# A change to a kernel

A Trainium2 kernel in raw Bass. Each change is traced through the code before it is run; then its result is given, and at the end why.

## The inputs

From the reference program:

~~~python
kernel_name = 'mk_xattn_ffn_d2_seqx_r8_87a907'
~~~

The reference program's inputs, by name, type and shape:

~~~text
x: float32 [16, 128, 128]
ctx_1024: float32 [16, 128, 128]
L0_xattn_Wq: float32 [128, 128]
L0_xattn_bq: float32 [128]
L0_xattn_Wk: float32 [128, 128]
L0_xattn_bk: float32 [128]
L0_xattn_Wv: float32 [128, 128]
L0_xattn_bv: float32 [128]
L0_xattn_Wo: float32 [128, 128]
L0_xattn_bo: float32 [128]
L0_ffn_gate_w: float32 [128, 8]
L0_ffn_gate_b: float32 [8]
L0_ffn_w1: float32 [8, 128, 512]
L0_ffn_b1: float32 [8, 512]
L0_ffn_w2: float32 [8, 512, 128]
L0_ffn_b2: float32 [8, 128]
L0_ffn_ws1: float32 [128, 512]
L0_ffn_bs1: float32 [512]
L0_ffn_ws2: float32 [512, 128]
L0_ffn_bs2: float32 [128]
L1_xattn_Wq: float32 [128, 1024]
L1_xattn_Wk: float32 [128, 1024]
L1_xattn_Wv: float32 [128, 1024]
L1_xattn_Wo: float32 [1024, 128]
L1_xattn_bo: float32 [128]
L1_ffn_Wg: float32 [8, 128]
L1_ffn_W1: float32 [8, 352, 128]
L1_ffn_W2: float32 [8, 352, 128]
L1_ffn_W3: float32 [8, 128, 352]
~~~

## The kernel

This version passes the check below. Parts that the changes do not touch are left out, as marked.

~~~python
from contextlib import ExitStack
import numpy as np
import concourse.bass as bass
from concourse import mybir
F32 = mybir.dt.float32
F32R = mybir.dt.float32r
U32 = mybir.dt.uint32
ALU = mybir.AluOpType
ACT = mybir.ActivationFunctionType
AX_X = mybir.AxisListType.X
B, S, D = 16, 128, 128
TOK = B * S
H = 16
HD0, HD1 = 8, 64
INNER1 = H * HD1
E = 8
HID0, HID1 = 512, 352
E0 = E + 1
EPS = 1e-5
GROUP = 512
NGROUP = TOK // GROUP
BPG = GROUP // S
QUADS = H // 4
UNITS = QUADS * BPG
SCALE0 = 1.0 / (D / H) ** 0.5
SCALE1 = HD1 ** -0.5
JOBS0 = HID0 // 128
JOBS1 = -(-HID1 // 128)
RING = 4
SLOTS = 6
def span(start, size):
    return slice(start, start + size) if isinstance(start, int) else bass.ds(start, size)
def until(eng, sem, value):
    if not isinstance(value, int) or value > 0:
        eng.wait_ge(sem, value)
def side_jobs(layer):
    at = {-1: [], NGROUP * UNITS: []}
    for n in range(NGROUP * UNITS):
        g, u = divmod(n, UNITS)
        at[n] = []
        if layer == 0:
            if u >= 14 and g < NGROUP - 1:
                at[n].append(("V", BPG * (g + 1) + u - 14))
            if u <= 1 and g:
                at[n].append(("V", BPG * g + u + 2))
        elif 1 <= n < NGROUP * UNITS - 3:
            at[n].append(("V", n + 3))
        if g and 1 <= u <= BPG:
            at[n].append(("O", BPG * (g - 1) + u - 1))
    at[-1] = [("V", b) for b in range(BPG)]
    at[NGROUP * UNITS] = [("O", BPG * (NGROUP - 1) + b) for b in range(BPG)]
    return at
def build(nc, a, out):
    c_dram = nc.dram_tensor("gates_by_expert", [2, E, TOK], F32, kind="Internal").ap()
    with ExitStack() as ctx:
        def sb(name, shape, dt=F32, stack=ctx):
            return stack.enter_context(nc.sbuf_tensor(name, shape, dt))
        def sem(name):
            return ctx.enter_context(nc.semaphore(name))
        bank = [ctx.enter_context(nc.psum_tensor(f"bank{i}", [128, GROUP], F32)) for i in range(8)]
        x = sb("x", [128, TOK])
        xn = sb("xn", [128, TOK])
        xt = sb("xt", [128, TOK])
        xt_hi = sb("xt_hi", [128, TOK], F32R)
        xt_lo = sb("xt_lo", [128, TOK], F32R)
        ct = sb("ct", [128, TOK])
        ct_hi = sb("ct_hi", [128, TOK], F32R)
        ct_lo = sb("ct_lo", [128, TOK], F32R)
        y = sb("y", [128, TOK])
        ident = sb("ident", [128, 128])
        expert_no = sb("expert_no", [128, E * B])
# ... lines 72 to 109 left out
        dve_n = [0]
        def seq(ins):
            dve_n[0] += 1
            ins.then_inc(dve, 1)
            return dve_n[0]
        def norm_vector(v, n):
            for t in range(B):
# ... lines 117 to 121 left out
            var = meanvar[:, :].rearrange("p (t k) -> p t k", k=2)[:, :, 1]
            v.tensor_scalar(veps[:, :], var, EPS, None, ALU.add).then_inc(norm_in, 1)
            v.wait_ge(pow_done, n + 1)
            for t in range(B):
# ... lines 126 to 128 left out
            for g in range(NGROUP):
                cols = slice(g * GROUP, (g + 1) * GROUP)
                v.wait_ge(xt_copied, NGROUP * n + g + 1)
                k = seq(v.tensor_copy(xt_hi[:, cols], xt[:, cols]))
# ... lines 133 to 135 left out
        def norm_pool(p, n):
            p.wait_ge(norm_in, n + 1)
            p.tensor_tensor(rstd[:, :], veps[:, :], minus_half[:, :], ALU.pow).then_inc(pow_done, 1)
        def norm_tensor(pe, n):
            for g in range(NGROUP):
                if g >= 2:
                    pe.wait_ge(xt_copied, NGROUP * n + g - 1)
                for b in range(BPG):
                    t = g * BPG + b
                    pe.wait_ge(xn_ready, B * n + t + 1)
                    ins = pe.transpose(bank[g % 2][:, b * 128:(b + 1) * 128], xn[:, t * D:(t + 1) * D], ident[:, :])
                ins.then_inc(xt_ps, 1)
        def norm_scalar(act, n):
            for g in range(NGROUP):
                act.wait_ge(xt_ps, NGROUP * n + g + 1)
                act.activation(xt[:, g * GROUP:(g + 1) * GROUP], bank[g % 2][:, :], ACT.Copy).then_inc(xt_copied, 1)
        class Attention:
            def __init__(self, l, stack):
# ... lines 154 to 157 left out
                self.qk_ps, self.qk_copied = s("qk_ps"), s("qk_copied")
                self.side_ps, self.side_done = s("side_ps"), s("side_done")
                self.scored, self.maxed, self.exped = s("scored"), s("maxed"), s("exped")
                self.inverted, self.normed = s("inverted"), s("normed")
# ... lines 162 to 164 left out
                self.halved, self.k_rest, self.k_ready, self.q_ready = s("halved"), s("k_rest"), s("k_ready"), s("q_ready")
                self.cols = QUADS * 128 if l == 0 else INNER1
                b_ = lambda name, shape, dt=F32: sb(name + n, shape, dt, stack)
                self.names = ("q", "k") if l == 0 else ("q", "k", "v")
                self.raw = {w: b_("raw_" + w, [128, self.cols]) for w in self.names}
                self.hi = {w: b_("hi_" + w, [128, self.cols], F32R) for w in self.names}
                self.lo = {w: b_("lo_" + w, [128, self.cols], F32R) for w in self.names}
                self.p = [b_(f"p{i}_", [128, 512]) for i in range(SLOTS)]
                self.pt = [b_(f"pt{i}_", [128, 512]) for i in range(2)]
                if l == 0:
                    self.wv, self.wo = b_("wv", [128, D]), b_("wo", [128, QUADS * D])
                    self.bq, self.bk, self.bv = b_("bq", [128, QUADS]), b_("bk", [128, QUADS]), b_("bv", [128, D])
                    self.bqs = b_("bqs", [128, QUADS])
                    self.q = [b_(f"q{i}_", [128, GROUP], F32R) for i in range(2)]
                    self.k = [b_(f"k{i}_", [128, BPG * 4 * S], F32R) for i in range(2)]
                    self.full = {w: b_("full" + w, [128, GROUP]) for w in "qk"}
                    self.half = {w: b_("half" + w, [128, GROUP], F32R) for w in "qk"}
                    self.kst = b_("kst", [128, GROUP], F32R)
                    self.v = b_("v", [128, BPG * H * 32])
                    self.ot = b_("ot", [128, QUADS * GROUP])
                else:
                    self.wo = b_("wo", [128, 8 * D])
                    self.q = [b_(f"q{i}_", [128, 2 * GROUP]) for i in range(2)]
                    self.k = [b_(f"k{i}_", [128, 2 * BPG * 2 * S]) for i in range(2)]
                    self.v = [b_(f"v{i}_", [128, BPG * 256]) for i in range(2)]
                    self.ot = b_("ot", [128, 8 * GROUP])
                self.qk_jobs = 2 if l == 0 else 4
                self.side_at = side_jobs(l)
                self.side_place = {}
                for n_ in sorted(self.side_at):
                    for job in self.side_at[n_]:
                        self.side_place[job] = len(self.side_place)
                self.out_per = 4 if l == 0 else 2
            def qk_at(self, n):
                r, k = n % 4, n // 4
                at = [(k + 2, r)] if r < self.qk_jobs else []
                return [(b, j) for b, j in at if b < QUADS * NGROUP]
        NU = NGROUP * UNITS
        def three(pe, ps, w_hi, w_lo, m_hi, m_lo):
            pe.matmul(ps, w_lo, m_hi, start=True, stop=False)
            pe.matmul(ps, w_hi, m_lo, start=False, stop=False)
            return pe.matmul(ps, w_hi, m_hi, start=False, stop=True)
        def att_tensor(pe, A):
            l = A.l
            qk_bank, side_bank = bank[6], bank[7]
            def qk_job(block, job):
                g, quad = divmod(block, QUADS)
                until(pe, A.qk_copied, A.qk_jobs * block + job)
                if l == 0:
                    w, at = "kq"[job], quad * 128
                else:
                    w, at = "qk"[job // 2], (2 * quad + job % 2) * 128
                hi, lo = (xt_hi, xt_lo) if w == "q" else (ct_hi, ct_lo)
                m = slice(g * GROUP, (g + 1) * GROUP)
                three(pe, qk_bank[:, :], A.hi[w][:, at:at + 128], A.lo[w][:, at:at + 128],
                      hi[:, m], lo[:, m]).then_inc(A.qk_ps, 1)
            def side_job(name, item):
                until(pe, A.side_done, A.side_place[name, item])
                if name == "V" and l == 0:
                    t = item
                    ins = pe.matmul(side_bank[:, 0:D], ct[:, t * S:(t + 1) * S], A.wv[:, :], start=True, stop=True)
                elif name == "V":
                    g, u = divmod(item, UNITS)
                    quad, b = divmod(u, BPG)
                    t = g * BPG + b
                    c, w = slice(t * S, (t + 1) * S), slice(quad * 256, (quad + 1) * 256)
                    ins = three(pe, side_bank[:, 0:256], ct_hi[:, c], ct_lo[:, c], A.hi["v"][:, w], A.lo["v"][:, w])
                else:
                    g, b = divmod(item, BPG)
                    pe.wait_ge(A.out_copied, (g + 1) * UNITS // A.out_per - (1 if l and b < 2 else 0))
                    parts = QUADS if l == 0 else 8
                    for i in range(parts):
                        ins = pe.matmul(side_bank[:, 0:D], A.ot[:, i * GROUP + b * S:i * GROUP + (b + 1) * S],
                                        A.wo[:, i * D:(i + 1) * D], start=(i == 0), stop=(i == parts - 1))
                ins.then_inc(A.side_ps, 1)
            def score(n):
                block, b = divmod(n, BPG)
                q, k = A.q[block % 2], A.k[block % 2]
                ps = bank[n % 2]
                if l == 0:
                    pe.wait_ge(A.k_ready, block + 1)
                    pe.wait_ge(A.q_ready, block + 1)
                else:
                    pe.wait_ge(A.qk_copied, 4 * (block + 1))
                until(pe, A.exped, n - 1)
                if l == 0:
                    ins = pe.matmul(ps[:, :], q[:, b * S:(b + 1) * S], k[:, b * 512:(b + 1) * 512],
                                    start=True, stop=True)
                else:
                    for pair in range(2):
                        at = (pair * BPG + b) * 256
                        ins = pe.matmul(ps[:, pair * 256:(pair + 1) * 256],
                                        q[:, pair * GROUP + b * S:pair * GROUP + (b + 1) * S],
                                        k[:, at:at + 256], start=True, stop=True)
                ins.then_inc(A.scored, 1)
            def turn(n):
                pe.wait_ge(A.normed, n + 1)
                until(pe, A.turned_v if n % 2 else A.turned_a, n // 2)
                for j in range(4):
                    ins = pe.transpose(bank[2 + n % 2][:, j * 128:(j + 1) * 128],
                                       A.p[n % SLOTS][:, j * 128:(j + 1) * 128], ident[:, :])
                ins.then_inc(A.turned, 1)
            def weigh(n):
                block, b = divmod(n, BPG)
                quad = block % QUADS
                g = n // UNITS
                pe.wait_ge(A.turned_v if n % 2 else A.turned_a, n // 2 + 1)
                chunk = n // A.out_per
                ps = bank[4 + chunk % 2]
                if n % A.out_per == 0:
                    until(pe, A.out_copied, chunk - 1)
                v_item = BPG * g + b if l == 0 else n
                pe.wait_ge(A.side_done, A.side_place["V", v_item] + 1)
                pt = A.pt[n % 2]
                for j in range(4):
                    if l == 0:
                        at = (b * H + 4 * quad + j) * 32
                        ins = pe.matmul(ps[32 * j:32 * j + 32, b * 128:(b + 1) * 128], A.v[:, at:at + 32],
                                        pt[:, j * 128:(j + 1) * 128], start=True, stop=True)
                    else:
                        pair, half = divmod(j, 2)
                        at = b * 256 + j * 64
                        col = pair * 256 + (b % 2) * 128
                        ins = pe.matmul(ps[64 * half:64 * half + 64, col:col + 128],
                                        A.v[block % 2][:, at:at + 64],
                                        pt[:, j * 128:(j + 1) * 128], start=True, stop=True)
                ins.then_inc(A.weighed, 1)
            pe.wait_ge(A.w_split, len(A.names))
            pe.wait_ge(A.w_loaded, 16 * A.n_loads)
            for block in range(2):
                for job in range(A.qk_jobs):
                    qk_job(block, job)
                if block == 0:
                    for job in A.side_at[-1]:
                        side_job(*job)
            for n in range(4):
                score(n)
            for n in range(NU):
                if n + 4 < NU:
                    score(n + 4)
                turn(n)
                for job in A.qk_at(n):
                    qk_job(*job)
                for job in A.side_at[n]:
                    side_job(*job)
                if n:
                    weigh(n - 1)
            weigh(NU - 1)
            for job in A.side_at[NU]:
                side_job(*job)
        def att_scalar(act, A):
            l = A.l
            def exps(n):
                act.wait_ge(A.maxed, n + 1)
                until(act, A.turned, n - SLOTS + 1)
                until(act, A.inverted, n - SLOTS + 1)
                for j in range(4):
                    col = (n % SLOTS) * 4 + j
                    ins = act.activation(A.p[n % SLOTS][:, j * 128:(j + 1) * 128],
                                         bank[n % 2][:, j * 128:(j + 1) * 128], ACT.Exp,
                                         bias=negmax[:, col:col + 1], scale=1.0, accum_out=total[:, col:col + 1])
                ins.then_inc(A.exped, 1)
            def copy_out(n):
                act.wait_ge(A.turned, n + 1)
                until(act, A.weighed, n - 1)
                act.activation(A.pt[n % 2][:, :], bank[2 + n % 2][:, :], ACT.Copy).then_inc(A.turned_a, 1)
            def qk_copy(block, job):
                quad = block % QUADS
                act.wait_ge(A.qk_ps, A.qk_jobs * block + job + 1)
                if l == 0:
                    w = "kq"[job]
                    until(act, A.q_ready if w == "q" else A.k_rest, block)
                    act.activation(A.full[w][:, :], bank[6][:, :], ACT.Identity,
                                   bias=(A.bqs if w == "q" else A.bk)[:, quad:quad + 1],
                                   scale=SCALE0 if w == "q" else 1.0).then_inc(A.qk_copied, 1)
                    return
                until(act, A.scored, BPG * (block - 1))
                pair = job % 2
                if job < 2:
                    act.activation(A.q[block % 2][:, pair * GROUP:(pair + 1) * GROUP], bank[6][:, :], ACT.Copy,
                                   scale=SCALE1).then_inc(A.qk_copied, 1)
                    return
                k = A.k[block % 2][:, pair * 1024:(pair + 1) * 1024].rearrange("p (b h s) -> p b h s", b=BPG, h=2)
                ps = bank[6][:, :].rearrange("p (b s) -> p b s", b=BPG)
                if block < 2:
                    act.wait_ge(A.cleared, 1 + block)
                act.activation(k[0:64, :, 0, :], ps[0:64], ACT.Copy)
                act.activation(k[64:128, :, 1, :], ps[64:128], ACT.Copy).then_inc(A.qk_copied, 1)
            if l == 0:
                act.wait_ge(A.cleared, 2)
            for block in range(2):
                for job in range(A.qk_jobs):
                    qk_copy(block, job)
            for n in range(3):
                exps(n)
            for n in range(NU):
                if n + 3 < NU:
                    exps(n + 3)
                if n % 2 == 0:
                    copy_out(n)
                for job in A.qk_at(n):
                    qk_copy(*job)
        def att_pool(p, A):
            if A.l == 0:
                p.memset(A.v[:, :], 0.0).then_inc(A.cleared, 1)
            else:
                for i in range(2):
                    p.memset(A.k[i][:, :], 0.0).then_inc(A.cleared, 1)
            for w in A.names:
                p.wait_ge(A.w_loaded, 16 * A.n_loads)
                p.tensor_copy(A.hi[w][:, :], A.raw[w][:, :]).then_inc(pool_own, 1)
                pool_n[0] += 1
                p.wait_ge(pool_own, pool_n[0])
                p.tensor_tensor(A.lo[w][:, :], A.raw[w][:, :], A.hi[w][:, :].bitcast(F32),
                                ALU.subtract).then_inc(A.w_split, 1)
            def rest(block, job):
                w = "kq"[job]
                p.wait_ge(A.halved, 2 * block + job + 1)
                if w == "k":
                    until(p, A.k_ready, block)
                else:
                    until(p, A.scored, BPG * (block - 1))
                p.tensor_tensor((A.kst if w == "k" else A.q[block % 2])[:, :], A.full[w][:, :],
                                A.half[w][:, :].bitcast(F32), ALU.subtract
                                ).then_inc(A.k_rest if w == "k" else A.q_ready, 1)
            if A.l == 0:
                for block in range(2):
                    for job in range(2):
                        rest(block, job)
            for n in range(NU):
                s = (n % SLOTS) * 4
                p.wait_ge(A.inverted, n + 1)
                pr = A.p[n % SLOTS][:, :].rearrange("p (h s) -> p h s", h=4)
                p.tensor_tensor(pr, pr, rtotal[:, s:s + 4].rearrange("p (h o) -> p h o", o=1).to_broadcast([128, 4, 128]),
                                ALU.mult).then_inc(A.normed, 1)
                if A.l == 0 and n % 4 in (1, 2) and n // 4 + 2 < QUADS * NGROUP:
                    rest(n // 4 + 2, n % 4 - 1)
        def att_vector(v, A):
            l = A.l
            def row_max(n):
                v.wait_ge(A.scored, n + 1)
                until(v, A.exped, n - SLOTS + 1)
                s = (n % SLOTS) * 4
                v.tensor_reduce(negmax[:, s:s + 4], bank[n % 2][:, :].rearrange("p (h s) -> p h s", h=4),
                                AX_X, ALU.max, negate=True).then_inc(A.maxed, 1)
            def invert(n):
                v.wait_ge(A.exped, n + 1)
                until(v, A.normed, n - SLOTS + 1)
                s = (n % SLOTS) * 4
                v.reciprocal(rtotal[:, s:s + 4], total[:, s:s + 4]).then_inc(A.inverted, 1)
            def copy_out(n):
                v.wait_ge(A.turned, n + 1)
                until(v, A.weighed, n - 1)
                v.tensor_copy(A.pt[n % 2][:, :], bank[2 + n % 2][:, :]).then_inc(A.turned_v, 1)
            def out_copy(chunk):
                v.wait_ge(A.weighed, A.out_per * (chunk + 1))
                g, c = divmod(chunk, UNITS // A.out_per)
                if g:
                    batches = BPG if l == 0 or c % 2 else 2
                    if c < (1 if l == 0 else 2):
                        v.wait_ge(A.side_ps, A.side_place["O", BPG * (g - 1) + batches - 1] + 1)
                ps = bank[4 + chunk % 2]
                if l == 0:
                    v.tensor_copy(A.ot[:, c * GROUP:(c + 1) * GROUP], ps[:, :]).then_inc(A.out_copied, 1)
                else:
                    quad, half = divmod(c, 2)
                    o = A.ot[:, 2 * quad * GROUP:(2 * quad + 2) * GROUP].rearrange("p (i s) -> p i s", i=2)
                    v.tensor_copy(o[:, :, half * 256:(half + 1) * 256],
                                  ps[:, :].rearrange("p (i s) -> p i s", i=2)).then_inc(A.out_copied, 1)
            def half(block, job):
                w = "kq"[job]
                v.wait_ge(A.qk_copied, 2 * block + job + 1)
                until(v, A.q_ready if w == "q" else A.k_rest, block)
                low_rows = masks[:, 0:1] if w == "q" else masks[:, 1:2]
                v.tensor_scalar(A.half[w][:, :], A.full[w][:, :], low_rows, None, ALU.mult).then_inc(A.halved, 1)
            def head_keys(block, heads):
                v.wait_ge(A.k_rest, block + 1)
                until(v, A.scored, BPG * (block - 1))
                kk = A.k[block % 2][:, :].rearrange("p (b h s) -> p b h s", b=BPG, h=4)
                for j in heads:
                    ins = v.tensor_scalar(kk[:, :, j, :], A.kst[:, :].bitcast(F32).rearrange("p (b s) -> p b s", b=BPG),
                                          masks[:, 2 + j:3 + j], None, ALU.mult)
                if heads[-1] == 3:
                    ins.then_inc(A.k_ready, 1)
            def side(name, item):
                v.wait_ge(A.side_ps, A.side_place[name, item] + 1)
                if name == "V" and l == 0:
                    b = item % BPG
                    until(v, A.weighed, UNITS * (item // BPG) - BPG + b + 1 if item >= BPG else 0)
                    if item < BPG:
                        v.wait_ge(A.cleared, 1)
                    vv = A.v[:, b * 512:(b + 1) * 512].rearrange("p (h c) -> p h c", h=H)[:, :, 0:HD0]
                    v.tensor_tensor(vv, bank[7][:, 0:D].rearrange("p (h c) -> p h c", h=H),
                                    A.bv[:, :].rearrange("p (h c) -> p h c", h=H), ALU.add).then_inc(A.side_done, 1)
                elif name == "V":
                    block, b = divmod(item, BPG)
                    until(v, A.weighed, item - 8 + 1)
                    v.tensor_copy(A.v[block % 2][:, b * 256:(b + 1) * 256], bank[7][:, 0:256]).then_inc(A.side_done, 1)
                else:
                    t = item
                    xs = x[:, t * D:(t + 1) * D]
                    v.tensor_tensor(xs, bank[7][:, 0:D], xs, ALU.add).then_inc(A.side_done, 1)
            if l == 0:
                v.wait_ge(A.w_loaded, 16 * A.n_loads)
                v.tensor_scalar(A.bqs[:, :], A.bq[:, :], SCALE0, None, ALU.mult).then_inc(A.cleared, 1)
                for block in range(2):
                    for job in range(2):
                        half(block, job)
                    head_keys(block, (0, 1, 2, 3))
                    if block == 0:
                        for job in A.side_at[-1]:
                            side(*job)
            else:
                for job in A.side_at[-1]:
                    side(*job)
            for n in range(4):
                row_max(n)
            for n in range(2):
                invert(n)
            for n in range(NU + 1):
                if n + 2 < NU:
                    invert(n + 2)
                if n + 4 < NU:
                    row_max(n + 4)
                if n < NU and n % 2:
                    copy_out(n)
                if n == NU:
                    out_copy(n // A.out_per - 1)
                if l == 0 and n < NU and n // 4 + 2 < QUADS * NGROUP:
                    block, r = n // 4 + 2, n % 4
                    if r in (1, 2):
                        half(block, r - 1)
                    if r in (2, 3):
                        head_keys(block, (0, 1) if r == 2 else (2, 3))
                for job in A.side_at[n]:
                    side(*job)
                if 0 < n < NU and n % A.out_per == 0:
                    out_copy(n // A.out_per - 1)
            v.wait_ge(A.side_done, len(A.side_place))
            v.sem_inc(phase, 1)
        router = {n: sem("router_" + n) for n in ("logits", "max", "exp", "ready", "turned", "copied", "stored")}
        def route_tensor(pe, l):
            pe.wait_ge(xt_copied, NGROUP * (2 * l + 2))
            for t in range(B):
                ins = pe.matmul(bank[6][:, t * E:(t + 1) * E], xt[:, t * S:(t + 1) * S], gw[l][:, :],
                                start=True, stop=True)
            ins.then_inc(router["logits"], 1)
            pe.wait_ge(router["ready"], l + 1)
            pe.transpose(bank[7][:, 0:128], combine[:, :], ident[:, :]).then_inc(router["turned"], 1)
        def route_vector(v, l):
            v.wait_ge(router["logits"], l + 1)
            lg = logit[:, :].rearrange("p (t e) -> p t e", e=E)
            ps = bank[6][:, 0:B * E].rearrange("p (t e) -> p t e", e=E)
            if l == 0:
                gbb = gb[:, :].rearrange("p (o e) -> p o e", o=1).to_broadcast([128, B, E])
                k = seq(v.tensor_tensor(lg, ps, gbb, ALU.add))
            else:
                k = seq(v.tensor_copy(lg, ps))
            v.wait_ge(dve, k)
# ... lines 524 to 534 left out
            if l == 0:
# ... lines 536 to 538 left out
                v.wait_ge(router["exp"], 1)
                k = seq(v.tensor_scalar(gone[:, :], gexp[:, :], 1.0, None, ALU.add))
                v.wait_ge(dve, k)
                k = seq(v.reciprocal(w[:, :, 0], gone[:, :]))
# ... lines 543 to 555 left out
            v.wait_ge(dve, k)
            v.tensor_tensor(combine[:, :], hot1[:, :], hot2[:, :], ALU.add).then_inc(router["ready"], 1)
            v.wait_ge(router["turned"], l + 1)
            v.tensor_copy(combine_t[:, :], bank[7][:, 0:128]).then_inc(router["copied"], 1)
        def route_scalar(act, l):
            if l == 0:
                act.wait_ge(router["max"], 1)
                act.activation(gexp[:, :], gdiff[:, :], ACT.Exp).then_inc(router["exp"], 1)
        def route_sync(sp, l):
            sp.wait_ge(router["copied"], l + 1)
            sp.dma_start(c_dram[l].rearrange("e (t s) -> (e t) s", t=B), combine_t[:, :]).then_inc(router["stored"], 16)
            sp.wait_ge(router["stored"], 16 * (l + 1))
        LAG = 3
        class Experts:
            def __init__(self, l, stack):
# ... lines 571 to 582 left out
                self.raw = {w: b_("raw_" + w, [128, c]) for w, c in self.parts.items()}
                self.hi = [{w: b_(f"hi{i}_" + w, [128, c], F32R) for w, c in self.parts.items()} for i in range(2)]
                self.lo = [{w: b_(f"lo{i}_" + w, [128, c], F32R) for w, c in self.parts.items()} for i in range(2)]
                self.gate = [b_(f"gate{i}_", [128, TOK]) for i in range(2)]
                self.h = [b_(f"h{i}_", [128, GROUP]) for i in range(RING)]
                self.h_hi = [b_(f"hh{i}_", [128, GROUP], F32R) for i in range(RING)]
                self.h_lo = [b_(f"hl{i}_", [128, GROUP], F32R) for i in range(RING)]
                self.act = [b_(f"act{i}_", [128, GROUP]) for i in range(RING)] if l else None
                self.b1 = [b_(f"b1_{i}_", [128, JOBS0]) for i in range(2)]
                self.bias_in = [s("bias_in_a"), s("bias_in_b")]
                self.weighted = b_("weighted", [128, GROUP])
                self.w_in, self.split = s("w_in"), s("split")
                self.gate_in = [s("gate_in_a"), s("gate_in_b")]
# ... lines 596 to 598 left out
            def loop(self, eng, body):
                body(0, 2)
                with eng.Fori(1, self.n // 2) as p:
                    body(p, 2)
                if self.n % 2:
                    body(self.n // 2, 1)
        def ffn_sync(sp, X, srcs, l):
            def body(pair, n):
                e0 = 2 * pair
                for i in range(n):
# ... lines 609 to 612 left out
                    if l == 0:
                        until(sp, X.hi_done, X.per * (e - 1))
                        sp.dma_start(X.b1[i][:, :], srcs["bias"][span(e * 128, 128), :]).then_inc(X.bias_in[i], 16)
                    if isinstance(e, int) and e == E:
                        continue
                    until(sp, X.y_read, NGROUP * (e - 1))
# ... lines 619 to 621 left out
        def ffn_pool(p, X):
            p.memset(y[:, :], 0.0).then_inc(X.y_zero, 1)
            p.wait_ge(pool_own, 1)
            def body(pair, n):
                e0 = 2 * pair
                for i in range(n):
                    e = e0 + i
                    p.wait_ge(X.w_in, 16 * len(X.parts) * (e + 1))
                    until(p, X.h_used, X.per * (e - 1))
                    for k, w in enumerate(X.parts):
                        p.tensor_tensor(X.hi[i][w][:, :], X.raw[w][:, :], zeros[:, 0:X.parts[w]],
                                        ALU.add).then_inc(X.split, 1)
                        p.wait_ge(X.split, len(X.parts) * e + k + 1)
                        p.tensor_tensor(X.lo[i][w][:, :], X.raw[w][:, :], X.hi[i][w][:, :].bitcast(F32),
                                        ALU.subtract).then_inc(X.raw_split, 1)
            X.loop(p, body)
        def ffn_tensor(pe, X):
            def hidden(e, i, j, base):
                tg, hb = divmod(j % X.per, X.nb)
                width = X.width(hb)
                m = slice(tg * GROUP, (tg + 1) * GROUP)
                c = slice(hb * 128, hb * 128 + width)
                if j % X.per == 0:
                    pe.wait_ge(X.raw_split, len(X.parts) * (e + 1))
                if X.l == 0:
                    until(pe, X.hi_done, base + j - 3)
                    three(pe, bank[j % 4][0:width, :], X.hi[i]["in"][:, c], X.lo[i]["in"][:, c],
                          xt_hi[:, m], xt_lo[:, m]).then_inc(X.h_ps, 1)
                else:
                    until(pe, X.multiplied, base + j - 1)
                    for k, w in enumerate(("in", "up")):
                        ins = three(pe, bank[2 * (j % 2) + k][0:width, :], X.hi[i][w][:, c], X.lo[i][w][:, c],
                                    xt_hi[:, m], xt_lo[:, m])
                    ins.then_inc(X.h_ps, 1)
            def outward(j, base, ubase):
                i = (j // X.per) % 2
                tg, hb = divmod(j % X.per, X.nb)
                width = X.width(hb)
                unit = j // X.nb
# ... lines 661 to 665 left out
                wc = slice(hb * 128, (hb + 1) * 128)
                hi, lo = X.hi[i]["out"][0:width, wc], X.lo[i]["out"][0:width, wc]
                hh, hl = X.h_hi[j % RING][0:width, :], X.h_lo[j % RING][0:width, :]
                pe.matmul(ps[:, :], lo, hh, start=(hb == 0), stop=False)
                pe.matmul(ps[:, :], hi, hl, start=False, stop=False)
                pe.matmul(ps[:, :], hi, hh, start=False, stop=(hb == X.nb - 1)).then_inc(X.h_used, 1)
            def body(pair, n):
                e0 = 2 * pair
                base, ubase = X.per * e0, NGROUP * e0
                for j in range(n * X.per):
                    hidden(e0 + j // X.per, j // X.per, j, base)
                    if not (isinstance(e0, int) and e0 == 0 and j < LAG):
                        outward(j - LAG, base, ubase)
            X.loop(pe, body)
# ... lines 680 to 683 left out
            for t in range(B):
                if t % 4 == 0:
                    if t == 0:
                        pe.wait_ge(X.y_read, NGROUP * X.n)
                        pe.wait_ge(X.y_added, NGROUP * E)
                    elif t >= 8:
                        pe.wait_ge(x_added, NGROUP * X.l + t // 4 - 1)
                ins = pe.transpose(bank[6 + (t // 4) % 2][:, (t % 4) * 128:(t % 4 + 1) * 128],
                                   y[:, t * S:(t + 1) * S], ident[:, :])
                if t % 4 == 3:
                    ins.then_inc(y_turned, 1)
        def ffn_scalar(act, X):
            def body(pair, n):
                e0 = 2 * pair
                base = X.per * e0
                for j in range(n * X.per):
# ... lines 700 to 713 left out
                    act.activation(X.act[r][0:width, :], bank[2 * (j % 2)][0:width, :], ACT.Silu).then_inc(X.acted, 1)
                    if not (isinstance(e0, int) and e0 == 0 and j == 0):
                        high(base, j - 1)
            def high(base, j):
                width, r = X.width(j % X.nb), j % RING
                act.wait_ge(X.multiplied, base + j + 1)
                until(act, X.h_used, base + j - 3)
                act.activation(X.h_hi[r][0:width, :], X.h[r][0:width, :], ACT.Copy).then_inc(X.hi_done, 1)
# ... lines 722 to 724 left out
        def ffn_vector(v, X):
            v.wait_ge(X.y_zero, 1)
            def low(base, j):
                width, r = X.width(j % X.nb), j % RING
                v.wait_ge(X.hi_done, base + j + 1)
                until(v, X.h_used, base + j - 3)
                v.tensor_tensor(X.h_lo[r][0:width, :], X.h[r][0:width, :], X.h_hi[r][0:width, :].bitcast(F32),
                                ALU.subtract).then_inc(X.lo_done, 1)
            def gather(p, j):
# ... lines 734 to 737 left out
                e = e0 + unit // NGROUP
                m = slice(tg * GROUP, (tg + 1) * GROUP)
                v.wait_ge(X.h_used, base + j + 1)
                ps = bank[4 + unit % 2]
                if isinstance(e, int) and e == E:
                    v.wait_ge(X.y_added, NGROUP * E)
                    v.scalar_tensor_tensor(out=y[:, m], in0=ps[:, :], scalar=b2[:, E:E + 1], in1=y[:, m],
                                           op0=ALU.add, op1=ALU.add).then_inc(X.y_read, 1)
                    return
                if tg == 0:
                    v.wait_ge(X.gate_in[i], 16 * p + 16)
                gate = X.gate[i][:, m]
                until(v, X.y_added, ubase + unit)
                if X.l == 0:
                    v.scalar_tensor_tensor(out=X.weighted[:, :], in0=ps[:, :], scalar=b2[:, span(e, 1)], in1=gate,
                                           op0=ALU.add, op1=ALU.mult).then_inc(X.y_read, 1)
                else:
                    v.tensor_tensor(X.weighted[:, :], ps[:, :], gate, ALU.mult).then_inc(X.y_read, 1)
                v.wait_ge(X.y_read, ubase + unit + 1)
                v.tensor_tensor(y[:, m], y[:, m], X.weighted[:, :], ALU.add).then_inc(X.y_added, 1)
            def body(p, n):
                base = 2 * X.per * p
                zero = isinstance(p, int) and p == 0
                for j in range(n * X.per):
                    if X.l == 0:
                        low(base, j)
                    else:
# ... lines 765 to 767 left out
                        v.tensor_tensor(X.h[r][0:width, :], bank[2 * (j % 2) + 1][0:width, :], X.act[r][0:width, :],
                                        ALU.mult).then_inc(X.multiplied, 1)
                        if not (zero and j == 0):
                            low(base, j - 1)
                    done = j - LAG - 1
# ... lines 773 to 782 left out
            for g in range(NGROUP):
                v.wait_ge(y_turned, NGROUP * X.l + g + 1)
                m = slice(g * GROUP, (g + 1) * GROUP)
                v.tensor_tensor(x[:, m], bank[6 + g % 2][:, :], x[:, m], ALU.add).then_inc(x_added, 1)
            v.wait_ge(x_added, NGROUP * (X.l + 1))
            v.sem_inc(phase, 1)
# ... lines 789 to 794 left out
        for l in range(2):
            with ExitStack() as st:
                A = Attention(l, st)
            with ExitStack() as st:
                X = Experts(l, st)
            parts.append((A, X))
        def att_loads(l, A):
            if l == 0:
                return [(A.raw["q"][:, :], a["wq0"]), (A.raw["k"][:, :], a["wk0"]), (A.wv[:, :], a["wv0"]),
                        (A.wo[:, :], a["wo0"]), (A.bq[:, :], a["bq"]), (A.bk[:, :], a["bk"]),
                        (A.bv[:, :], a["bv"].to_broadcast([128, D]))]
            return [(A.raw["q"][:, :], a["wq1"]), (A.raw["k"][:, :], a["wk1"]), (A.raw["v"][:, :], a["wv1"]),
                    (A.wo[:, :], a["wo1"])]
# ... lines 808 to 811 left out
        N_FIRST = len(first_loads) + 4
        block = ctx.enter_context(nc.Block())
# ... lines 814 to 849 left out
        def _(act):
            act.wait_ge(loaded, 16 * N_FIRST)
            for l, (A, X) in enumerate(parts):
                norm_scalar(act, 2 * l)
                act.wait_ge(phase, 2 * l) if l else None
                att_scalar(act, A)
                act.wait_ge(phase, 2 * l + 1)
                norm_scalar(act, 2 * l + 1)
                route_scalar(act, l)
                ffn_scalar(act, X)
                act.wait_ge(phase, 2 * l + 2)
        @block.gpsimd
        def _(p):
            p.memset(zeros[:, :], 0.0).then_inc(pool_own, 1)
            p.wait_ge(loaded, 16 * N_FIRST)
            for l, (A, X) in enumerate(parts):
# ... lines 866 to 868 left out
                bb = bo[l][:, :].rearrange("p (o d) -> p o d", o=1).to_broadcast([128, B, D])
                p.tensor_tensor(xv, xv, bb, ALU.add).then_inc(bo_ready, 1)
                att_pool(p, A)
                p.wait_ge(phase, 2 * l + 1)
# ... lines 873 to 876 left out
        def _(v):
            v.wait_ge(loaded, 16 * N_FIRST)
            k = seq(v.tensor_copy(ct_hi[:, :], ct[:, :]))
            v.wait_ge(dve, k)
            v.tensor_tensor(ct_lo[:, :], ct[:, :], ct_hi[:, :].bitcast(F32), ALU.subtract).then_inc(ctx_split, 1)
            for l, (A, X) in enumerate(parts):
                norm_vector(v, 2 * l)
                v.wait_ge(bo_ready, l + 1)
                att_vector(v, A)
                norm_vector(v, 2 * l + 1)
                route_vector(v, l)
                ffn_vector(v, X)
def kernel(**inputs):
# ... lines 890 to 895 left out
    def replicated(w):
        wt = w.T.reshape(D, QUADS, 1, 32)
        return np.broadcast_to(wt, (D, QUADS, 4, 32)).reshape(D, QUADS * 128)
    def replicated_bias(b):
        bt = b.reshape(QUADS, 1, 32)
        return np.broadcast_to(bt, (QUADS, 4, 32)).reshape(QUADS, 128).T
    def chunks(w, width):
        e, hid, o = w.shape
        whole = np.zeros((e, width, o), w.dtype)
        whole[:, :hid] = w
        return whole.reshape(e, width // 128, 128, o).transpose(0, 2, 1, 3).reshape(e * 128, -1)
# ... lines 907 to 935 left out
    for name, value in arrays.items():
        value = np.ascontiguousarray(value)
        named["in_" + name] = value
        aps[name] = nc.dram_tensor("in_" + name, value.shape, mybir.dt.from_np(value.dtype), kind="ExternalInput").ap()
    result = nc.dram_tensor("result", (B, S, D), F32, kind="ExternalOutput").ap()
# ... lines 941 to 944 left out
~~~

## The check

Each version is built for the chip and then run in the instruction-level simulator with its race detector on. The run must end, and the outputs must be finite and agree with the reference within bounds. A version can fail by a data race, a semaphore race, a deadlock, NaN or inf, wrong values, a read of memory that it has not written, or a refusal by the build. The simulator fills memory that was never written with NaN and refuses most reads of bytes that still belong to an earlier tile.

## Change 1, to the kernel above

~~~diff
--- before.py
+++ after.py
@@ -34,7 +34,7 @@
     if not isinstance(value, int) or value > 0:
         eng.wait_ge(sem, value)
 def side_jobs(layer):
-    at = {-1: [], NGROUP * UNITS: []}
+    at = {-1: [("V", b) for b in range(BPG)]}
     for n in range(NGROUP * UNITS):
         g, u = divmod(n, UNITS)
         at[n] = []
@@ -43,11 +43,13 @@
                 at[n].append(("V", BPG * (g + 1) + u - 14))
             if u <= 1 and g:
                 at[n].append(("V", BPG * g + u + 2))
-        elif 1 <= n < NGROUP * UNITS - 3:
-            at[n].append(("V", n + 3))
-        if g and 1 <= u <= BPG:
-            at[n].append(("O", BPG * (g - 1) + u - 1))
-    at[-1] = [("V", b) for b in range(BPG)]
+            batches = [u - 3] if 3 <= u < 3 + BPG else []
+        else:
+            if 1 <= n < NGROUP * UNITS - 3:
+                at[n].append(("V", n + 3))
+            batches = [u - 1] if 1 <= u <= BPG else []
+        if g:
+            at[n] += [("O", BPG * (g - 1) + b) for b in batches]
     at[NGROUP * UNITS] = [("O", BPG * (NGROUP - 1) + b) for b in range(BPG)]
     return at
 def build(nc, a, out):
@@ -196,9 +198,8 @@
                         self.side_place[job] = len(self.side_place)
                 self.out_per = 4 if l == 0 else 2
             def qk_at(self, n):
-                r, k = n % 4, n // 4
-                at = [(k + 2, r)] if r < self.qk_jobs else []
-                return [(b, j) for b, j in at if b < QUADS * NGROUP]
+                block, job = divmod(n + 9, 4)
+                return [(block, job)] if job < self.qk_jobs and 2 <= block < QUADS * NGROUP else []
         NU = NGROUP * UNITS
         def three(pe, ps, w_hi, w_lo, m_hi, m_lo):
             pe.matmul(ps, w_lo, m_hi, start=True, stop=False)
@@ -206,7 +207,7 @@
             return pe.matmul(ps, w_hi, m_hi, start=False, stop=True)
         def att_tensor(pe, A):
             l = A.l
-            qk_bank, side_bank = bank[6], bank[7]
+            qk_bank = bank[6]
             def qk_job(block, job):
                 g, quad = divmod(block, QUADS)
                 until(pe, A.qk_copied, A.qk_jobs * block + job)
@@ -220,21 +221,22 @@
                       hi[:, m], lo[:, m]).then_inc(A.qk_ps, 1)
             def side_job(name, item):
                 until(pe, A.side_done, A.side_place[name, item])
+                side_ps = bank[7][:, 0:D if name == "O" or l == 0 else 256]
                 if name == "V" and l == 0:
                     t = item
-                    ins = pe.matmul(side_bank[:, 0:D], ct[:, t * S:(t + 1) * S], A.wv[:, :], start=True, stop=True)
+                    ins = pe.matmul(side_ps, ct[:, t * S:(t + 1) * S], A.wv[:, :], start=True, stop=True)
                 elif name == "V":
                     g, u = divmod(item, UNITS)
                     quad, b = divmod(u, BPG)
                     t = g * BPG + b
                     c, w = slice(t * S, (t + 1) * S), slice(quad * 256, (quad + 1) * 256)
-                    ins = three(pe, side_bank[:, 0:256], ct_hi[:, c], ct_lo[:, c], A.hi["v"][:, w], A.lo["v"][:, w])
+                    ins = three(pe, side_ps, ct_hi[:, c], ct_lo[:, c], A.hi["v"][:, w], A.lo["v"][:, w])
                 else:
                     g, b = divmod(item, BPG)
                     pe.wait_ge(A.out_copied, (g + 1) * UNITS // A.out_per - (1 if l and b < 2 else 0))
                     parts = QUADS if l == 0 else 8
                     for i in range(parts):
-                        ins = pe.matmul(side_bank[:, 0:D], A.ot[:, i * GROUP + b * S:i * GROUP + (b + 1) * S],
+                        ins = pe.matmul(side_ps, A.ot[:, i * GROUP + b * S:i * GROUP + (b + 1) * S],
                                         A.wo[:, i * D:(i + 1) * D], start=(i == 0), stop=(i == parts - 1))
                 ins.then_inc(A.side_ps, 1)
             def score(n):
@@ -299,17 +301,19 @@
                         side_job(*job)
             for n in range(4):
                 score(n)
-            for n in range(NU):
+            for job in A.qk_at(-1):
+                qk_job(*job)
+            for n in range(NU + 2):
                 if n + 4 < NU:
                     score(n + 4)
-                turn(n)
-                for job in A.qk_at(n):
-                    qk_job(*job)
-                for job in A.side_at[n]:
-                    side_job(*job)
-                if n:
-                    weigh(n - 1)
-            weigh(NU - 1)
+                if n < NU:
+                    turn(n)
+                    for job in A.qk_at(n):
+                        qk_job(*job)
+                    for job in A.side_at[n]:
+                        side_job(*job)
+                if n >= 2:
+                    weigh(n - 2)
             for job in A.side_at[NU]:
                 side_job(*job)
         def att_scalar(act, A):
@@ -357,13 +361,13 @@
                     qk_copy(block, job)
             for n in range(3):
                 exps(n)
-            for n in range(NU):
+            for n in range(NU + 1):
+                for job in A.qk_at(n - 1):
+                    qk_copy(*job)
                 if n + 3 < NU:
                     exps(n + 3)
-                if n % 2 == 0:
-                    copy_out(n)
-                for job in A.qk_at(n):
-                    qk_copy(*job)
+                if n and (n - 1) % 2 == 0:
+                    copy_out(n - 1)
         def att_pool(p, A):
             if A.l == 0:
                 p.memset(A.v[:, :], 0.0).then_inc(A.cleared, 1)
@@ -448,22 +452,23 @@
                     ins.then_inc(A.k_ready, 1)
             def side(name, item):
                 v.wait_ge(A.side_ps, A.side_place[name, item] + 1)
+                side_ps = bank[7][:, 0:D if name == "O" or l == 0 else 256]
                 if name == "V" and l == 0:
                     b = item % BPG
                     until(v, A.weighed, UNITS * (item // BPG) - BPG + b + 1 if item >= BPG else 0)
                     if item < BPG:
                         v.wait_ge(A.cleared, 1)
                     vv = A.v[:, b * 512:(b + 1) * 512].rearrange("p (h c) -> p h c", h=H)[:, :, 0:HD0]
-                    v.tensor_tensor(vv, bank[7][:, 0:D].rearrange("p (h c) -> p h c", h=H),
+                    v.tensor_tensor(vv, side_ps.rearrange("p (h c) -> p h c", h=H),
                                     A.bv[:, :].rearrange("p (h c) -> p h c", h=H), ALU.add).then_inc(A.side_done, 1)
                 elif name == "V":
                     block, b = divmod(item, BPG)
                     until(v, A.weighed, item - 8 + 1)
-                    v.tensor_copy(A.v[block % 2][:, b * 256:(b + 1) * 256], bank[7][:, 0:256]).then_inc(A.side_done, 1)
+                    v.tensor_copy(A.v[block % 2][:, b * 256:(b + 1) * 256], side_ps).then_inc(A.side_done, 1)
                 else:
                     t = item
                     xs = x[:, t * D:(t + 1) * D]
-                    v.tensor_tensor(xs, bank[7][:, 0:D], xs, ALU.add).then_inc(A.side_done, 1)
+                    v.tensor_tensor(xs, side_ps, xs, ALU.add).then_inc(A.side_done, 1)
             if l == 0:
                 v.wait_ge(A.w_loaded, 16 * A.n_loads)
                 v.tensor_scalar(A.bqs[:, :], A.bq[:, :], SCALE0, None, ALU.mult).then_inc(A.cleared, 1)
@@ -481,25 +486,26 @@
                 row_max(n)
             for n in range(2):
                 invert(n)
-            for n in range(NU + 1):
+            for n in range(NU + 3):
+                if 0 < n <= NU:
+                    for job in A.side_at[n - 1]:
+                        side(*job)
                 if n + 2 < NU:
                     invert(n + 2)
+                if n <= NU and n and (n - 1) % 2:
+                    copy_out(n - 1)
                 if n + 4 < NU:
                     row_max(n + 4)
-                if n < NU and n % 2:
-                    copy_out(n)
-                if n == NU:
-                    out_copy(n // A.out_per - 1)
                 if l == 0 and n < NU and n // 4 + 2 < QUADS * NGROUP:
                     block, r = n // 4 + 2, n % 4
                     if r in (1, 2):
                         half(block, r - 1)
                     if r in (2, 3):
                         head_keys(block, (0, 1) if r == 2 else (2, 3))
-                for job in A.side_at[n]:
-                    side(*job)
-                if 0 < n < NU and n % A.out_per == 0:
-                    out_copy(n // A.out_per - 1)
+                if n > 2 and (n - 2) % A.out_per == 0:
+                    out_copy((n - 2) // A.out_per - 1)
+            for job in A.side_at[NU]:
+                side(*job)
             v.wait_ge(A.side_done, len(A.side_place))
             v.sem_inc(phase, 1)
         router = {n: sem("router_" + n) for n in ("logits", "max", "exp", "ready", "turned", "copied", "stored")}
~~~

### Trace

1. Hunks in order.
 - `side_jobs`: `at[-1]` is set first. Layer 0 O jobs move from u=1..4 to u=3..6; layer 1 O jobs stay at u=1..4.
 - `qk_at`: (block, job) = divmod(n+9, 4), one unit earlier than before, starting at n=-1 (bank 6).
 - `att_tensor`: `side_ps` names bank 7's slice; `qk_at(-1)` is issued after the four first scores; the loop runs to NU+1; `weigh` lags by 2 (banks 4/5).
 - `att_scalar`: the loop runs to NU; qk copies of n-1 come first, then `exps(n+3)`, then the even `copy_out(n-1)`.
 - `att_vector`: side jobs of n-1 come first, odd `copy_out(n-1)` next, `out_copy` lags by 2, and the last sides follow the loop.

2. Numbers: NGROUP=4, BPG=4, UNITS=16, NU=64, QUADS*NGROUP=16 blocks. Are all jobs issued once, and in the same order on both sides?
 - qk: n=-1 gives (2,0), n=0 (2,1), n=3 (3,0). Block 15 in layer 0 is at n=51,52; in layer 1 (15,3) is at n=54. TensorE walks -1, then 0..63; ScalarE walks n-1 for n=0..64. The lists agree.
 - Sides: TensorE walks -1, 0..63, 64. VectorE walks -1, then n-1 for n=1..64, then 64. `side_place` is numbered over `sorted(self.side_at)`, the same order.
 - `weigh`: n=2..65 gives 0..63.
 - Even copies run to 62 at ScalarE n=63; odd copies to 63 at VectorE n=64.
 - `out_copy`, layer 0: chunk 0 at n=6, chunk 15 at n=66. Layer 1: chunk 0 at n=4, chunk 31 at n=66. `n > 2` keeps chunk -1 out. Counts close.

3. Does the lag of `weigh` deadlock the transposes? `turn(n)` waits for copy n-2 through `turned_a` or `turned_v` >= n//2. That copy sits in iteration n-1 of its engine and waits `weighed` >= n-3, met by `weigh(n-4)` in TensorE iteration n-2. For n=10: copy 8 on ScalarE iteration 9 needs `weigh(6)`, TensorE iteration 8. No cycle. `pt[n % 2]` is overwritten only after `weigh(n-2)`, and bank 2+n%2 only after its copy.

4. Scores and exps. `score(n+4)` needs `exped` >= n+3, so `exps(n+2)` in ScalarE iteration n-1. That needs `row_max(n+2)`, VectorE iteration n-2, which needs `score(n+2)`, TensorE iteration n-2. VectorE iteration n-2 starts with sides of n-3 and `copy_out(n-3)`, which needs `weigh(n-5)`, TensorE iteration n-3. Each link goes back at least one iteration. `p` slots: `exps(n)` waits `turned` >= n-5, so slot n-6 has been turned.

5. Can the earlier qk job overwrite something live?
 - Bank 6: the job waits `qk_copied` >= qk_jobs*block+job. (2,0) in layer 0 needs 4, all from the ScalarE prologue; in layer 1 it needs 8.
 - Layer 1 `q`/`k` slots: the copy of (b,0) waits `scored` >= 4(b-1), so `score(4b-5)`, issued in TensorE iteration 4b-9 ahead of that qk job. For b=2 it is `score(3)`, before `qk_at(-1)`; it needs only `exps(1)`, in the ScalarE prologue. The last copy of block b is ScalarE iteration 4b-5, and `score(4b)` is in TensorE iteration 4b-4.
 - Layer 0 `full`: the copy of (b,0) waits `k_rest` >= b, met by `rest(b-1,0)` at GpSimd n=4b-11; (b,1) waits `q_ready` >= b, at n=4b-10. `rest` waits `halved`, so both readers of `full` are finished. `half(b,0)` in VectorE iteration 4b-7 follows a copy in ScalarE iteration 4b-8. `head_keys` ends in iteration 4b-5, before `score(4b)` needs it.

6. Layer 0 V jobs: does VectorE wait for a `weigh` that TensorE cannot reach? Item 4g is issued at n=16g-2; its side waits `weighed` >= 16g-3, so `weigh(16g-4)`, which ends that same TensorE iteration. No second side job stands between them, because V is at u=14,15,0,1 and O at u=3..6. For g=1: V(4) at n=14, VectorE iteration 15, `weigh(12)` at the end of TensorE iteration 14. V(6) at n=16 needs `weigh(14)`, TensorE iteration 16. First use of V(7) is `weigh(19)`, TensorE iteration 21; it is done by VectorE iteration 18.

7. Layer 0 O jobs. O of group g-1 waits `out_copied` >= 4g, so chunk 4g-1, at VectorE iteration 16g+2, which needs `weigh(16g-1)`, TensorE iteration 16g+1. The first O is at 16g+3, so the shift to u=3 fits the lag. Left at u=1 it would precede that `weigh`.
 The overwrite, chunk 4g, is at VectorE iteration 16g+6 and waits `side_ps` for O of b=3, issued in TensorE iteration 16g+6. Is that a cycle? The O job needs the side of b=2, which VectorE performs at the start of iteration 16g+6, before `out_copy`. `turn(16g+6)` needs only `copy_out(16g+4)`. So the O job is reached and the wait ends.

8. Layer 1 O jobs, with two side jobs in one iteration. At n=16G+1, V(n+3) precedes O of b=0, which needs V's `side_done`. V's side is in VectorE iteration n+1 and waits `weigh(n-5)`, TensorE iteration n-3: closed. O of b<2 needs `out_copied` >= 8G-1, chunk 8G-2, VectorE iteration 16G; b=2 at 16G+3 needs chunk 8G-1, VectorE iteration 16G+2, fed by `weigh(16G-1)` at TensorE iteration 16G+1. The overwrite chunks 8G and 8G+1 run at VectorE 16G+4 and 16G+6, waiting on O b=1 (u=2) and b=3 (u=4). No cycle.

9. Banks 4/5. `weigh` that opens a chunk waits `out_copied` >= chunk-1. In layer 1, for n=8, chunk 4, that is chunk 2, in VectorE iteration 8; `weigh(8)` is in TensorE iteration 10. Layer 0, n=8: chunk 2 needs chunk 0, VectorE iteration 6; TensorE iteration 10. The Trainium skill on PSUM makes two engines in one bank and quadrant at once an error. Banks 6 and 7 are likewise alternated by `qk_copied` and `side_done`; banks 0/1 are read by VectorE, then ScalarE after `maxed`, and rewritten after `exped`.

10. New names. In `bank[7][:, 0:D if name == "O" or l == 0 else 256]` the conditional is the slice's end, so widths are 128 or 256 as before. ScalarE and VectorE still do the PSUM reads; GpSimd gets none. Buffers do not grow. `xt_lo` for group 0 serves blocks 0 to 3; block 4 at n=7 comes after scores that depend on VectorE attention work following `norm_vector`. Its middle lines and part of `__init__` are left out.

11. The tail. `side_at[64]` on TensorE follows `weigh(63)` and waits `out_copied` 16 in layer 0, or 31/32 in layer 1. VectorE reaches its last chunk in iteration 66 before the last sides, so both run out together, and `side_done` reaches `len(A.side_place)`.

12. Weighing: no fault was found. The riskiest new access is layer 0 chunk 4g overwriting `ot` while O jobs of the previous group now run at u=3..6. It is closed by `v.wait_ge(A.side_ps, A.side_place["O", BPG * (g - 1) + batches - 1] + 1)`, which step 7 shows can be met. The forecast is a pass; the residual risk is a missed cycle among four engines.

Verdict before the run: it passes the check (chance of passing: 91 in 100).

### Result

The version passed the check.

## Why change 1 passed

A near version failed with a data race:

~~~text
PsumBankConflict: PSUM bank conflict (core 0): DVE READ(bank7) and the earlier PE WRITE(bank7) both use PSUM bank 7, partitions 0-31, and nothing orders them: the earlier instruction is PE instruction #24 and engine DVE is only synchronized with PE instructions through #23.
Prior Instruction I-291 :  PE Matmult out=[dt.float32@bank7_set+256:[[512, 128], [1, 128]]] in=[dt.float32@wv0_set:[[128, 128], [1, 128]], dt.float32@ct_set+128:[[2048, 128], [1, 128]]] start_tensor_calc=True stop_tensor_calc=True tile_size=(128, 128) tile_position=(0, 0)  update:S[side_ps0]++1
[cut]
~~~

From that version to this one:

~~~diff
--- before.py
+++ after.py
@@ -44,5 +44,5 @@
             if u <= 1 and g:
                 at[n].append(("V", BPG * g + u + 2))
-            batches = {3: [0], 4: [1, 2], 5: [3]}.get(u, [])
+            batches = [u - 3] if 3 <= u < 3 + BPG else []
         else:
             if 1 <= n < NGROUP * UNITS - 3:
@@ -201,6 +201,4 @@
                 block, job = divmod(n + 9, 4)
                 return [(block, job)] if job < self.qk_jobs and 2 <= block < QUADS * NGROUP else []
-            def side_ps_at(self, job):
-                return GROUP // 2 * (self.side_place[job] % 2)
         NU = NGROUP * UNITS
         def three(pe, ps, w_hi, w_lo, m_hi, m_lo):
@@ -223,6 +221,6 @@
                       hi[:, m], lo[:, m]).then_inc(A.qk_ps, 1)
             def side_job(name, item):
-                until(pe, A.side_done, A.side_place[name, item] - 1)
-                side_ps = bank[7][:, A.side_ps_at((name, item)):][:, 0:D if name == "O" or l == 0 else 256]
+                until(pe, A.side_done, A.side_place[name, item])
+                side_ps = bank[7][:, 0:D if name == "O" or l == 0 else 256]
                 if name == "V" and l == 0:
                     t = item
@@ -455,5 +453,5 @@
             def side(name, item):
                 v.wait_ge(A.side_ps, A.side_place[name, item] + 1)
-                side_ps = bank[7][:, A.side_ps_at((name, item)):][:, 0:D if name == "O" or l == 0 else 256]
+                side_ps = bank[7][:, 0:D if name == "O" or l == 0 else 256]
                 if name == "V" and l == 0:
                     b = item % BPG
@@ -490,4 +488,7 @@
                 invert(n)
             for n in range(NU + 3):
+                if 0 < n <= NU:
+                    for job in A.side_at[n - 1]:
+                        side(*job)
                 if n + 2 < NU:
                     invert(n + 2)
@@ -502,7 +503,4 @@
                     if r in (2, 3):
                         head_keys(block, (0, 1) if r == 2 else (2, 3))
-                if 0 < n <= NU:
-                    for job in A.side_at[n - 1]:
-                        side(*job)
                 if n > 2 and (n - 2) % A.out_per == 0:
                     out_copy((n - 2) // A.out_per - 1)
~~~

The easiest place to break was bank 7, shared by TensorE side jobs and VectorE `side` reads. The kept line is `until(pe, A.side_done, A.side_place[name, item])`: job k is written only after VectorE has finished all k earlier jobs. VectorE in turn waits `side_ps` for its own job, so the bank is never written and read together.

The near version split the bank with `GROUP // 2 * (self.side_place[job] % 2)` and waited only for `A.side_place[name, item] - 1`. For place 1 that value is 0, so `until` issues no wait. The message fits: PE writes `bank7_set+256` from `wv0_set` and `ct_set+128`, which is layer 0 V job 1. DVE is synchronized only through #23, one PE instruction short of that #24. The DVE read is likely `side("V", 0)`; the message does not print it.

Columns 0 to 127 and 256 to 383 do not overlap. The deciding rule, in the Trainium skill's PSUM page and in the message alike, counts bank and 32-partition quadrant, not address. Splitting the bank therefore gains no safe overlap.

The printed counts of jobs also close, and the order of the iterations lets the new lags meet their waits. No chip run is shown for either version: not run.

The trace in hindsight. The forecast was right. Step 9 decided it, with "alternated by `qk_copied` and `side_done`", though it did not quote the bank 7 wait; step 12 ranked `ot` as riskiest instead.

False words, none changing the outcome:
- Step 4, "Each link goes back at least one iteration": `row_max(n+2)` and `score(n+2)` are both in iteration n-2, zero back; `score` is issued first there.
- Step 5, `score(3)` "needs only `exps(1)`": in layer 1 it also waits `qk_copied` >= 4, met in the ScalarE prologue.
- Step 7, `turn(16g+6)` "needs only `copy_out(16g+4)`": it also waits `normed` >= 16g+7, fed by `invert(16g+6)` in VectorE iteration 16g+4.
- Steps 1 and 4 put the odd `copy_out` of a VectorE iteration straight after the sides: `invert(n+2)` stands between them, and it waits for `exps(n+2)`, issued in ScalarE iteration n-1.

Step 10 leaned on left-out lines of `norm_vector`. The pass settles the doubt about a missed cycle in the checker.

To carry over. When one PSUM bank is shared by a TensorE writer and a VectorE reader, check that the writer waits for every earlier read of that bank and quadrant. Giving the two disjoint column halves does not permit relaxing that wait by one job.
